# A change to a kernel

A Trainium2 kernel in raw Bass. Each change is traced through the code before it is run; then its result is given, and at the end why.

## The reference

~~~python
import numpy as np
import jax
import jax.numpy as jnp
def _softmax(x, axis=-1):
    return jax.nn.softmax(x, axis=axis)
def _gelu(x):
    return jax.nn.gelu(x, approximate=True)
def _silu(x):
    return jax.nn.silu(x)
def _sigmoid(x):
    return jax.nn.sigmoid(x)
def _layernorm(x, axis=-1, eps=1e-05):
    m = jnp.mean(x, axis=axis, keepdims=True)
    v = jnp.var(x, axis=axis, keepdims=True)
    return (x - m) / jnp.sqrt(v + eps)
def _scatter_add(tgt, idx, src, axis=0):
    return tgt.at[idx].add(src)
def _segment_sum(src, seg, n):
    return jax.ops.segment_sum(src, seg, n)
kernel_name = 'mk_rec_standalone_d1_rec_r8_c248be'
def setup_inputs(seed: int=0):
    np.random.seed(seed)
    _w = jnp.asarray
    def _rec_inputs():
        import jax
        import jax.numpy as jnp
        _rk = jax.random.key(seed)
        r_feature = -0.0002422 + 0.999987 * jax.random.normal(jax.random.fold_in(_rk, 1), (512, 200, 64), jnp.float32)
        return r_feature
    r_feature = _rec_inputs()
    def _L0_rec_setup():
        import jax, jax.numpy as jnp
        import numpy as np
        B, F, E = (256, 200, 64)
        key = jax.random.key(seed)
        k1, k2 = jax.random.split(key)
        feature = jax.random.normal(k1, (B, F, E), dtype=jnp.float32)
        weight = 0.01 * jax.random.normal(k2, (F, E, E), dtype=jnp.float32)
        return {'feature': feature, 'weight': weight}
    _L0_rec_all = _L0_rec_setup()
    _L0_rec_in = {k: v for k, v in _L0_rec_all.items() if k in ('weight',)}
    del _L0_rec_all
    return {'r_feature': r_feature, 'L0_rec_weight': _L0_rec_in['weight']}
def reference(r_feature, L0_rec_weight):
    import jax
    import jax.numpy as jnp
    def _L0_rec_ref(feature, weight):
        import jax, jax.numpy as jnp
        import numpy as np
        B, F, E = (256, 200, 64)
        bilinear = jnp.einsum('bie,ied->bid', feature, weight)
        out = jnp.einsum('bid,bjd->bij', bilinear, feature)
        return out
    y = _L0_rec_ref(r_feature, L0_rec_weight)
    return y
_drawn_inputs = setup_inputs
def setup_inputs(seed=0):
    import zlib
    import numpy as np
    out = dict(_drawn_inputs(seed))
    spreads = {}
    factors = {}
    for name, (base, spread) in spreads.items():
        noise = np.random.default_rng([zlib.crc32(name.encode()), seed]).standard_normal(out[name].shape)
        drawn = base * np.exp(spread * noise) if base else spread * noise
        out[name] = jnp.asarray(drawn.astype(out[name].dtype))
    for name, factor in factors.items():
        out[name] = (out[name] * factor).astype(out[name].dtype)
    return out
~~~

## The kernel

This version passes the check below.

~~~python
import concourse.bass as bass
from concourse import mybir
F32 = mybir.dt.float32
BATCH, FIELDS, EMB = 512, 200, 64
GROUPS, SLOTS = 8, 64
MAIN, REST = 96, 8
TOP = MAIN + REST
PIECES = 3
PIECE = MAIN // PIECES
MIX = [(16 * m, 8, 2) for m in range(5)] + [(80, 4, 2), (88, 4, 2), (MAIN, 4, 1)]
MIXES = len(MIX)
MADE = FIELDS // 2
BANK = 512
BANK_PAIRS = 4
UNIT_SAMPLES = 2
SCORES = SLOTS // UNIT_SAMPLES
MIX_AFTER = (7, 9, 12, 14, 17, 20, 22, 24)
UNITS = SCORES + MIXES
STEPS = 8
STEP_SLOTS = SLOTS // STEPS
STEP_UNITS = STEP_SLOTS // UNIT_SAMPLES
NEXT_STEPS_AFTER = {28: 0, 30: 1}
STEPS_AFTER = {STEP_UNITS * n + 2: n + 2 for n in range(STEPS - 2)}
EXPANSIONS = 3
TILE_UNITS = 2
TILES = SCORES // TILE_UNITS
TILE_SLOTS = 4
def half_rows(h):
    return slice(h * EMB, (h + 1) * EMB)
def position(m):
    return sum(width * banks for _, width, banks in MIX[:m])
def engine_of(u):
    return 0 if u % 2 == 0 or u % 8 == 7 else 1
def fields_by_position():
    made = [[], []]
    for first, width, banks in MIX:
        if first == MAIN:
            for h in range(2):
                made[h] += range(first + h * width, first + (h + 1) * width)
        else:
            for bank in range(banks):
                for h in range(2):
                    a = h * TOP + first + bank * width
                    made[h ^ bank] += range(a, a + width)
    return [made[h] + made[1 - h] for h in range(2)]
def order(g):
    for u in range(SCORES):
        yield "score", g, u
        if u in MIX_AFTER and g + 1 < GROUPS:
            yield "mix", g + 1, MIX_AFTER.index(u)
def count_copies():
    copies, number = [], {}
    units = [("mix", 0, m) for m in range(MIXES)] + [unit for g in range(GROUPS) for unit in order(g)]
    a = d = 0
    for n, (kind, g, k) in enumerate(units):
        engine = 0 if kind == "mix" else engine_of(k)
        a, d = a + (engine == 0), d + (engine == 1)
        copies.append((a, d))
        number[kind, g, k] = n
    return copies, number
COPIES, NUMBER = count_copies()
STRIDE = [COPIES[MIXES - 1 + UNITS][e] - COPIES[MIXES - 1][e] for e in range(2)]
def build(nc, x, x_rest, weight, weight_rest, out, out_rest):
    sb = lambda name, shape: nc.alloc_sbuf_tensor(name, shape, F32)
    w_sb = sb("w_sb", [128, TOP, EMB])
    x_in = sb("x_in", [128, TOP, SLOTS])
    x_now = sb("x_now", [128, SLOTS, TOP])
    made = sb("made", [128, 2, SLOTS, MADE])
    mixed = sb("mixed", [128, SLOTS, FIELDS])
    tile = sb("tile", [128, TILE_SLOTS, 2, TILE_UNITS, UNIT_SAMPLES * FIELDS])
    psum = nc.alloc_psum_tensor("psum", [128, 2 * BANK_PAIRS, BANK], F32)
    sem = nc.alloc_semaphore
    zeroed = sem("zeroed")
    w_loaded = [sem(f"w_loaded{p}") for p in range(PIECES + 1)]
    x_loaded = [sem(f"x_loaded{p}") for p in range(PIECES + 1)]
    x_placed = sem("x_placed")
    mixed_placed = sem("mixed_placed")
    unit_ready = sem("unit_ready")
    copied = [sem("copied_act"), sem("copied_dve")]
    slot_out = [sem(f"slot_out{s}") for s in range(TILE_SLOTS)]
    def piece_of(m):
        return MIX[m][0] // PIECE
    with nc.Block() as block:
        @block.sync
        def _(sp):
            def load_x(g, p):
                if p < PIECES:
                    fields = slice(p * PIECE, (p + 1) * PIECE)
                    sp.dma_start(x_in[:, fields, :], x[g, :, fields, :]).then_inc(x_loaded[p], 16)
                else:
                    sp.dma_start(x_in[half_rows(0), MAIN:TOP, :], x_rest[g]).then_inc(x_loaded[p], 16)
            def load_w(p):
                if p < PIECES:
                    fields = slice(p * PIECE, (p + 1) * PIECE)
                    sp.dma_start(w_sb[:, fields, :], weight[:, fields, :]).then_inc(w_loaded[p], 16)
                else:
                    sp.dma_start(w_sb[half_rows(0), MAIN:TOP, :], weight_rest[:]).then_inc(w_loaded[p], 16)
            for p in range(PIECES + 1):
                load_x(0, p)
                load_w(p)
            for g in range(GROUPS):
                for t in range(TILES):
                    k = g * TILES + t
                    s = k % TILE_SLOTS
                    for u in range(TILE_UNITS * t, TILE_UNITS * (t + 1)):
                        e = engine_of(u)
                        sp.wait_ge(copied[e], COPIES[NUMBER["score", g, u]][e])
                    sp.dma_start(out[g, t], tile[0:MAIN, s]).then_inc(slot_out[s], 16)
                    sp.dma_start(out_rest[g, t], tile[MAIN:TOP, s, 0]).then_inc(slot_out[s], 16)
                    if g + 1 < GROUPS and t == (3 if g == 0 else 0):
                        sp.wait_ge(x_placed, STEPS * (g + 1))
                        sp.wait_ge(unit_ready, NUMBER["mix", g, MIXES - 1] + 1)
                        for p in range(PIECES + 1):
                            load_x(g + 1, p)
            for s in range(TILE_SLOTS):
                sp.wait_ge(slot_out[s], 32 * (GROUPS * TILES // TILE_SLOTS))
        @block.gpsimd
        def _(pool):
            nc.gpsimd.memset(x_in[half_rows(1), MAIN:TOP, :], 0.0).then_inc(zeroed, 1)
            pool.wait_ge(zeroed, 1)
            for g in range(GROUPS):
                for p in range(PIECES + 1):
                    pool.wait_ge(x_loaded[p], 16 * (g + 1))
                for c in range(STEPS):
                    if g > 0:
                        pool.wait_ge(unit_ready, NUMBER["score", g - 1, (c + 1) * STEP_UNITS - 1] + 1)
                    slots = slice(c * STEP_SLOTS, (c + 1) * STEP_SLOTS)
                    nc.gpsimd.tensor_copy(
                        x_now[:, slots, :], x_in[:, :, slots].rearrange("p f s -> p s f")).then_inc(x_placed, 1)
        @block.tensor
        def _(pe):
            def banks_free(n, g=None):
                old = n - BANK_PAIRS
                for e in range(2):
                    if old >= 0 and (old == 0 or COPIES[old][e] > COPIES[old - 1][e]):
                        if g is None:
                            yield copied[e], COPIES[old][e]
                        else:
                            yield copied[e], g * STRIDE[e] + (COPIES[old][e] - STRIDE[e])
            def mix(n, m):
                first, width, banks = MIX[m]
                bank = n % BANK_PAIRS * 2
                for r in range(width):
                    for swap in range(2):
                        for h in range(1 if first == MAIN else 2):
                            field = first + swap * width + r
                            last = nc.tensor.matmul(
                                psum[half_rows(h ^ swap), bank + (swap if banks == 2 else 0),
                                     r * SLOTS:(r + 1) * SLOTS],
                                w_sb[half_rows(h), field, :], x_in[half_rows(h), field, :],
                                start=True, stop=True)
                last.then_inc(unit_ready, 1)
            def score(n, u):
                bank = n % BANK_PAIRS * 2
                for a in range(UNIT_SAMPLES):
                    slot = UNIT_SAMPLES * u + a
                    for h, rows in enumerate((TOP, MAIN)):
                        last = nc.tensor.matmul(
                            psum[0:rows, bank + h, a * FIELDS:(a + 1) * FIELDS],
                            x_now[half_rows(h), slot, 0:rows], mixed[half_rows(h), slot, :], start=True, stop=True)
                last.then_inc(unit_ready, 1)
            def wait_step(g, u):
                if u % STEP_UNITS == 0:
                    steps = u // STEP_UNITS + 1
                    pe.wait_ge(x_placed, g * STEPS + steps)
                    pe.wait_ge(mixed_placed, g * (EXPANSIONS * STEPS) + EXPANSIONS * steps)
            for m in range(MIXES):
                n = NUMBER["mix", 0, m]
                for free, value in banks_free(n):
                    pe.wait_ge(free, value)
                pe.wait_ge(x_loaded[piece_of(m)], 16)
                pe.wait_ge(w_loaded[piece_of(m)], 16)
                mix(n, m)
            with pe.Fori(0, GROUPS - 1) as g:
                x_there = 16 * g + 32
                pe.compute_val(x_there)
                for kind, to, k in order(1):
                    n = NUMBER[kind, to, k]
                    (free, value), = banks_free(n, g)
                    pe.compute_val(value)
                    if kind == "mix":
                        pe.wait_ge(w_loaded[piece_of(k)], 16)
                        pe.wait_ge(free, value)
                        pe.wait_ge(x_loaded[piece_of(k)], x_there)
                        mix(n, k)
                    else:
                        pe.wait_ge(free, value)
                        wait_step(g, k)
                        score(n, k)
            for _, g, u in order(GROUPS - 1):
                n = NUMBER["score", g, u]
                for free, value in banks_free(n):
                    pe.wait_ge(free, value)
                wait_step(g, u)
                score(n, u)
        def copies(eng, copy, engine):
            def score(g, u):
                n = NUMBER["score", g, u]
                k = g * TILES + u // TILE_UNITS
                eng.wait_ge(unit_ready, n + 1)
                if k >= TILE_SLOTS:
                    eng.wait_ge(slot_out[k % TILE_SLOTS], 32 * (k // TILE_SLOTS))
                bank = n % BANK_PAIRS * 2
                copy(tile[0:TOP, k % TILE_SLOTS, :, u % TILE_UNITS, :],
                     psum[0:TOP, bank:bank + 2, 0:UNIT_SAMPLES * FIELDS]).then_inc(copied[engine], 1)
            def mix(g, m):
                _, width, banks = MIX[m]
                n = NUMBER["mix", g, m]
                bank = n % BANK_PAIRS * 2
                if m == 0 and g >= 2:
                    eng.wait_ge(mixed_placed, EXPANSIONS * STEPS * (g - 1))
                eng.wait_ge(unit_ready, n + 1)
                at = position(m)
                copy(made[:, g % 2, :, at:at + width * banks].rearrange("p s (k r) -> p s k r", k=banks),
                     psum[:, bank:bank + banks, 0:width * SLOTS].rearrange("p k (r s) -> p s k r", s=SLOTS)
                     ).then_inc(copied[engine], 1)
            def place(g, c):
                if c == 0:
                    eng.wait_ge(copied[0], COPIES[NUMBER["mix", g, MIXES - 1]][0])
                if g > 0:
                    eng.wait_ge(unit_ready, NUMBER["score", g - 1, (c + 1) * STEP_UNITS - 1] + 1)
                slots = slice(c * STEP_SLOTS, (c + 1) * STEP_SLOTS)
                copy(mixed[:, slots, 0:MADE], made[:, g % 2, slots, :]).then_inc(mixed_placed, 1)
                for h in range(2):
                    copy(mixed[half_rows(h), slots, MADE:FIELDS],
                         made[half_rows(1 - h), g % 2, slots, :]).then_inc(mixed_placed, 1)
            if engine == 0:
                for m in range(MIXES):
                    mix(0, m)
            else:
                for c in NEXT_STEPS_AFTER.values():
                    place(0, c)
            for g in range(GROUPS):
                for kind, to, k in order(g):
                    if kind == "mix":
                        if engine == 0:
                            mix(to, k)
                        continue
                    if engine_of(k) == engine:
                        score(g, k)
                    if engine == 1 and k in STEPS_AFTER:
                        place(g, STEPS_AFTER[k])
                    if engine == 1 and k in NEXT_STEPS_AFTER and g + 1 < GROUPS:
                        place(g + 1, NEXT_STEPS_AFTER[k])
        @block.scalar
        def _(act):
            copies(act, nc.scalar.copy, 0)
        @block.vector
        def _(dve):
            copies(dve, nc.vector.tensor_copy, 1)
def kernel(r_feature, L0_rec_weight):
    import numpy as np
    import concourse.bacc as bacc
    from concourse.bass_utils import run_bass_kernel_spmd
    x = np.asarray(r_feature).reshape(GROUPS, SLOTS, FIELDS, EMB).transpose(0, 3, 2, 1)
    x_main = np.ascontiguousarray(np.concatenate([x[:, :, 0:MAIN], x[:, :, TOP:FIELDS]], axis=1))
    x_rest = np.ascontiguousarray(x[:, :, MAIN:TOP])
    w = np.asarray(L0_rec_weight).transpose(1, 0, 2)
    w_main = np.ascontiguousarray(np.concatenate([w[:, 0:MAIN], w[:, TOP:FIELDS]], axis=0))
    w_rest = np.ascontiguousarray(w[:, MAIN:TOP])
    nc = bacc.Bacc("TRN2", target_bir_lowering=False, num_devices=1)
    inputs = {"x_dram": x_main, "x_rest_dram": x_rest, "w_dram": w_main, "w_rest_dram": w_rest}
    args = [nc.dram_tensor(n, a.shape, F32, kind="ExternalInput").ap() for n, a in inputs.items()]
    shapes = {"out_dram": (GROUPS, TILES, MAIN, 2, TILE_UNITS, UNIT_SAMPLES * FIELDS),
              "out_rest_dram": (GROUPS, TILES, REST, TILE_UNITS, UNIT_SAMPLES * FIELDS)}
    args += [nc.dram_tensor(n, s, F32, kind="ExternalOutput").ap() for n, s in shapes.items()]
    build(nc, *args)
    r = run_bass_kernel_spmd(nc, [inputs], core_ids=[0]).results[0]
    main = r["out_dram"].reshape(GROUPS, TILES, MAIN, 2, TILE_UNITS, UNIT_SAMPLES, FIELDS)
    main = main.transpose(3, 0, 1, 4, 5, 6, 2).reshape(2, BATCH, FIELDS, MAIN)
    rest = r["out_rest_dram"].reshape(GROUPS, TILES, REST, TILE_UNITS, UNIT_SAMPLES, FIELDS)
    rest = rest.transpose(0, 1, 3, 4, 5, 2).reshape(BATCH, FIELDS, REST)
    rows = [np.argsort(fields) for fields in fields_by_position()]
    return np.concatenate([main[0][:, rows[0]], rest[:, rows[0]], main[1][:, rows[1]]], axis=2)
~~~

## The check

Each version is built for the chip and then run in the instruction-level simulator with its race detector on. The run must end, and the outputs must be finite and agree with the reference within bounds. A version can fail by a data race, a semaphore race, a deadlock, NaN or inf, wrong values, a read of memory that it has not written, or a refusal by the build. The simulator fills memory that was never written with NaN and refuses most reads of bytes that still belong to an earlier tile.

## Change 1, to the kernel above

~~~diff
--- before.py
+++ after.py
@@ -21,10 +21,13 @@
 STEP_UNITS = STEP_SLOTS // UNIT_SAMPLES
 NEXT_STEPS_AFTER = {28: 0, 30: 1}
 STEPS_AFTER = {STEP_UNITS * n + 2: n + 2 for n in range(STEPS - 2)}
-EXPANSIONS = 3
+POOL_STEPS = [("x", c) for c in range(6)] + [("rows", 0), ("x", 6), ("rows", 1), ("x", 7)]
+POOL_STEPS += [("rows", c) for c in range(2, STEPS)]
 TILE_UNITS = 2
 TILES = SCORES // TILE_UNITS
 TILE_SLOTS = 4
+def crossed_before(step):
+    return sum(what == "rows" for what, _ in POOL_STEPS[:POOL_STEPS.index(step)])
 def half_rows(h):
     return slice(h * EMB, (h + 1) * EMB)
 def position(m):
@@ -75,6 +78,7 @@
     x_loaded = [sem(f"x_loaded{p}") for p in range(PIECES + 1)]
     x_placed = sem("x_placed")
     mixed_placed = sem("mixed_placed")
+    crossed = sem("crossed")
     unit_ready = sem("unit_ready")
     copied = [sem("copied_act"), sem("copied_dve")]
     slot_out = [sem(f"slot_out{s}") for s in range(TILE_SLOTS)]
@@ -121,12 +125,25 @@
             for g in range(GROUPS):
                 for p in range(PIECES + 1):
                     pool.wait_ge(x_loaded[p], 16 * (g + 1))
-                for c in range(STEPS):
-                    if g > 0:
+                for step in POOL_STEPS:
+                    what, c = step
+                    slots = slice(c * STEP_SLOTS, (c + 1) * STEP_SLOTS)
+                    if step == ("rows", 0):
+                        pool.wait_ge(copied[0], COPIES[NUMBER["mix", g, MIXES - 1]][0])
+                    if g > 0 and what == "x":
                         pool.wait_ge(unit_ready, NUMBER["score", g - 1, (c + 1) * STEP_UNITS - 1] + 1)
-                    slots = slice(c * STEP_SLOTS, (c + 1) * STEP_SLOTS)
-                    nc.gpsimd.tensor_copy(
-                        x_now[:, slots, :], x_in[:, :, slots].rearrange("p f s -> p s f")).then_inc(x_placed, 1)
+                    if g > 0 or crossed_before(step):
+                        pool.wait_ge(crossed, 2 * (STEPS * g + crossed_before(step)))
+                    if what == "x":
+                        nc.gpsimd.tensor_copy(
+                            x_now[:, slots, :], x_in[:, :, slots].rearrange("p f s -> p s f")).then_inc(x_placed, 1)
+                    else:
+                        pool.wait_ge(x_placed, STEPS * g + min(STEPS, 6 + c))
+                        for h in range(2):
+                            if h == 1:
+                                pool.wait_ge(crossed, 2 * (STEPS * g + c) + 1)
+                            nc.gpsimd.tensor_copy(mixed[half_rows(h), slots, MADE:FIELDS],
+                                                  made[half_rows(1 - h), g % 2, slots, :]).then_inc(crossed, 1)
         @block.tensor
         def _(pe):
             def banks_free(n, g=None):
@@ -163,7 +180,8 @@
                 if u % STEP_UNITS == 0:
                     steps = u // STEP_UNITS + 1
                     pe.wait_ge(x_placed, g * STEPS + steps)
-                    pe.wait_ge(mixed_placed, g * (EXPANSIONS * STEPS) + EXPANSIONS * steps)
+                    pe.wait_ge(mixed_placed, g * STEPS + steps)
+                    pe.wait_ge(crossed, g * (2 * STEPS) + 2 * steps)
             for m in range(MIXES):
                 n = NUMBER["mix", 0, m]
                 for free, value in banks_free(n):
@@ -208,7 +226,8 @@
                 n = NUMBER["mix", g, m]
                 bank = n % BANK_PAIRS * 2
                 if m == 0 and g >= 2:
-                    eng.wait_ge(mixed_placed, EXPANSIONS * STEPS * (g - 1))
+                    eng.wait_ge(mixed_placed, STEPS * (g - 1))
+                    eng.wait_ge(crossed, 2 * STEPS * (g - 1))
                 eng.wait_ge(unit_ready, n + 1)
                 at = position(m)
                 copy(made[:, g % 2, :, at:at + width * banks].rearrange("p s (k r) -> p s k r", k=banks),
@@ -221,9 +240,6 @@
                     eng.wait_ge(unit_ready, NUMBER["score", g - 1, (c + 1) * STEP_UNITS - 1] + 1)
                 slots = slice(c * STEP_SLOTS, (c + 1) * STEP_SLOTS)
                 copy(mixed[:, slots, 0:MADE], made[:, g % 2, slots, :]).then_inc(mixed_placed, 1)
-                for h in range(2):
-                    copy(mixed[half_rows(h), slots, MADE:FIELDS],
-                         made[half_rows(1 - h), g % 2, slots, :]).then_inc(mixed_placed, 1)
             if engine == 0:
                 for m in range(MIXES):
                     mix(0, m)
~~~

### Trace

1. The hunks, in order.
   - Constants: `EXPANSIONS` goes. `POOL_STEPS` comes in: x0..x5, rows0, x6, rows1, x7, rows2..rows7. So does `crossed_before(step)`.
   - A semaphore `crossed` is allocated.
   - The Pool loop walks `POOL_STEPS`. It still fills `x_now` and now also `mixed[.., MADE:FIELDS]` from the other half of `made`.
   - PE `wait_step`: the `mixed_placed` target is rescaled to 8 per group, and a `crossed` wait of 16 per group is added.
   - ACT `mix`: the wait before reusing `made` is split over the two semaphores.
   - `place`: the two cross-half copies are removed from DVE.

2. Names. `EXPANSIONS` was used in `wait_step` and in `mix`, and both uses are replaced. `POOL_STEPS` has 6+1+1+1+1+6 = 16 entries, with x0..x7 and rows0..rows7 once each. `crossed_before` gives 0 for x0..x5 and rows0, 1 for x6 and rows1, 2 for x7 and rows2, and 7 for rows7. For a rows step it therefore equals c.

3. Do the `crossed` waits on Pool ever ask for more than was issued earlier?
   - g=0: rows0 has no pre-wait because the value is 0. Its h=0 copy makes 1, the wait is `2*(0+0)+1` = 1, and h=1 makes 2. x6 waits 2. rows1 waits 2, then 3 between its halves, and ends at 4. x7 waits 4. rows7 waits 14, then 15, and ends at 16.
   - g=1: x0 waits 2*8 = 16, which was reached. rows3 waits 22, then 23.
   - g=7: rows7 ends at 128.
   Every target is the sum of this engine's earlier increments, so no self-wait blocks, and each wait has one possible set of increments.

4. Do the `x_placed` waits on Pool hold? rows0 asks for 8g+6, with x0..x5 issued. rows1 asks for 8g+7, with x6 issued. rows2 asks for min(8,8), with x7 issued, and the later ones stay at 8. All are met by earlier instructions.

5. Read of `made` by Pool. The writers are the ACT mix copies into `made[:, g % 2]`. rows0 waits `copied[0]` at `COPIES[NUMBER["mix", g, 7]][0]`. At g=0 that is 8, all of ACT's first copies. Every mix copy is ACT's, since `engine = 0 if kind == "mix"`, and ACT is strict FIFO. rows1..rows7 follow on the same queue behind that wait. The MIX widths are 5*16+8+8+4 = 100 = `MADE`, so every column is written. In the MAIN entry, `swap` takes 0 and 1 and fills both PSUM halves. No unwritten bytes are read.

6. Overwrite of `mixed` by Pool: has the PE finished reading group g-1's slots? The `unit_ready` wait is now only under `what == "x"`, so rows steps have none of their own.
   - rows0 stands behind x5, whose wait is score(g-1, 23). That covers chunk 0 (units 0..3).
   - rows1 stands behind x6 (unit 27), which covers chunk 1.
   - rows2..rows7 stand behind x7 (unit 31), which covers all chunks.
   Matmuls complete in program order, so a later unit's increment covers the earlier ones. The sequencer passes these waits before the rows instructions are issued. Closed for every chunk.

7. Reuse of `made` by ACT. mix(g,0) for g>=2 overwrites the half used by group g-2. It waits `mixed_placed` 8*(g-1) and `crossed` 16*(g-1). At g=2 these are 8 and 16, exactly the 8 DVE copies and 16 Pool copies of group 0. At g=7 they are 48 and 96, the totals through group 5. Both readers are covered. Group g-1's reads go to the other half.

8. PE reads of `mixed`. Chunk c of group g needs DVE columns 0..99 and Pool columns 100..199. `mixed_placed` 8g+c+1 matches one increment per `place`, issued in order c=0..7: 0 and 1 come early, 2..7 follow from `STEPS_AFTER` at k=2,6,..,22. `crossed` 16g+2(c+1) matches rows0..rowsc. In group 0, chunk 0 waits for 1 and 2. In group 7, chunk 7 waits for 64 and 128. Inside `Fori` the values are again linear in g, in the same form as the `x_placed` wait, and `g*8+steps` now serves two semaphores. The number of distinct expressions does not grow.

9. DVE and Pool both write `mixed`, but columns 0..99 and 100..199 are disjoint. Both only read `made`. DVE's `place` keeps its `copied[0]` and `unit_ready` waits, so its remaining copy loses nothing with the removed block.

10. Cores within Pool. The Trainium skill's GPSIMD reference warns that consecutive Pool instructions are no barrier between Q7 cores. Does a rows copy read what Pool wrote? It reads `made`, which ACT wrote behind a semaphore. Its output columns were last written by Pool one group earlier, and x0 of this group waited `crossed` 16g. For `x_now`, rows2 of the previous group waited for all x steps. No dependence between cores is left open.

11. Legality. The copy is F32, SBUF to SBUF, 64 partitions, starting at 0 and 64 crosswise, with shape [64, 8, 100] on both sides. No PSUM operand appears. The GPSIMD reference describes core k serving its own 16 partitions, yet its warning speaks of a Pool instruction reading partitions a different core wrote, so a shifted start is contemplated. No stated rule bars 0 against 64, but the Trainium skill does not say outright that the shift is allowed; a small doubt stays here.

12. Cycles. Pool's new dependence is rows0 of g on mix(g,7).
   - For g=0 the mixes come first on PE and ACT and need only loads and bank frees.
   - For g>=1, mix(g,7) sits after score(g-1,24). That needs chunk 6 of g-1, and Pool finished issuing all of g-1's rows before reaching group g.
   - mix(g,k) also needs x loaded for g. SP issues that load after `x_placed` 8g, which includes x7 of g-1, behind rows0 and rows1 of g-1. Those depend on mix(g-1,7), an earlier event.
   - For the first reload, SP waits at t=3 of group 0 for scores up to u=7 (chunks 0 and 1), fed by rows0 and rows1. mix(1,0) comes after u=7, so nothing on this path needs group 1.
   - ACT's wait for `crossed` 16*(g-1) sits in group g-1 after u=7. PE has by then consumed all of group g-2's rows.
   The chain always points backward.

13. `x_in` reload. SP still waits for all eight x steps of the group; the rows steps never touch `x_in`. Delaying x6 and x7 only delays the load. `unit_ready` for mix(g,7) guards the PE reads as before.

14. Weighing. Counts match on all four consumers, and no cycle was found. The riskiest new access is Pool's overwrite of `mixed` without its own `unit_ready` wait; the preceding x step's wait on `NUMBER["score", g - 1, (c + 1) * STEP_UNITS - 1] + 1` closes it because of the order in `POOL_STEPS`. What remains is the partition-shifted Pool copy. The forecast is a pass.

Verdict before the run: it passes the check (chance of passing: 90 in 100).

### Result

The version passed the check. It also gave the right result on a Trainium2 chip.

## Why change 1 passed

A near version failed with a data race:

~~~text
RaceCondition: Serialization hazard (Pool instruction with Q7 core 4 reading SBUF partitions 64-79 then Pool instruction with Q7 core 0 reading SBUF partitions 64-79): the earlier instruction is Pool instruction #11 and engine Pool is only synchronized with Pool instructions through #5 when the current instruction issues; two Q7 cores both reading, or both writing, the same 16 SBUF partitions at the same time can corrupt data and hang the Pool engine (seen on trn2 hardware). Make the Pool engine wait for the earlier instruction's completion before it issues the current one.
Earlier instruction:
[cut]
~~~

From that version to this one:

~~~diff
--- before.py
+++ after.py
@@ -27,4 +27,6 @@
 TILES = SCORES // TILE_UNITS
 TILE_SLOTS = 4
+def crossed_before(step):
+    return sum(what == "rows" for what, _ in POOL_STEPS[:POOL_STEPS.index(step)])
 def half_rows(h):
     return slice(h * EMB, (h + 1) * EMB)
@@ -131,9 +133,14 @@
                     if g > 0 and what == "x":
                         pool.wait_ge(unit_ready, NUMBER["score", g - 1, (c + 1) * STEP_UNITS - 1] + 1)
+                    if g > 0 or crossed_before(step):
+                        pool.wait_ge(crossed, 2 * (STEPS * g + crossed_before(step)))
                     if what == "x":
                         nc.gpsimd.tensor_copy(
                             x_now[:, slots, :], x_in[:, :, slots].rearrange("p f s -> p s f")).then_inc(x_placed, 1)
                     else:
+                        pool.wait_ge(x_placed, STEPS * g + min(STEPS, 6 + c))
                         for h in range(2):
+                            if h == 1:
+                                pool.wait_ge(crossed, 2 * (STEPS * g + c) + 1)
                             nc.gpsimd.tensor_copy(mixed[half_rows(h), slots, MADE:FIELDS],
                                                   made[half_rows(1 - h), g % 2, slots, :]).then_inc(crossed, 1)
~~~

The rule comes from the message: two Q7 cores that both read, or both write, the same 16 partitions at the same time can corrupt data and hang the Pool engine. Cores are counted from the operand's start partition.

An x step copies from partition 0, so core 4 reads partitions 64-79. The h=0 rows copy reads `made[half_rows(1 - h), ...]` from partition 64, so core 0 reads 64-79. `made` and `x_in` are different buffers, yet the partitions coincide. The near version has no wait for the x copy's completion between the two; its message names core 4 and then core 0 reading 64-79, which fits only an x step followed by an h=0 rows copy, since the rows copies cover 64 partitions and use cores 0 to 3.

Here `pool.wait_ge(x_placed, STEPS * g + min(STEPS, 6 + c))` covers every x copy issued before: 6 for rows0, 7 for rows1, 8 from rows2 in group 0. In the other direction, x6 waits for `crossed` 2, x7 for 4, and x0 of group g for 16g, so no x copy overlaps an earlier rows copy. Dropping only one of these waits was not run.

Before the change, the Pool copies all started at partition 0. The one shifted instruction, the memset of `x_in[half_rows(1), ...]`, was followed by `pool.wait_ge(zeroed, 1)`.

The trace in hindsight. The forecast was right. Steps 3 and 4 counted the deciding waits correctly, but only to show that they can be met. Step 10 asked about Pool reading what Pool wrote and did not reach the hazard of two cores reading, or two cores writing, the same partitions in different buffers. Step 14 therefore named the overwrite of `mixed` as the riskiest access, which is sound but not the place where the near version broke. The doubt in step 11, whether a Pool copy may read from partition 64 and write from 0, is settled by the build and by the right result on the chip.

To carry over. When Pool copies with different start partitions are placed next to each other, work out which Q7 core reads and writes each 16 partitions, counted from each operand's start, and check for a completion wait wherever two cores meet, even when the buffers differ.
